# A change to a kernel

A Trainium2 kernel in Tile for eight cores. Each change is traced through the code before it is run; then its result is given, and at the end why.

## The inputs

From the reference program:

~~~python
kernel_name = 'mk_conv_seq_d1_conv_nhwc256_f00ea6'
~~~

The reference program's inputs, by name, type and shape, before any split over the cores:

~~~text
x: bfloat16 [16, 64, 64, 256]
L0_conv_qkv_w: bfloat16 [256, 768]
L0_conv_qkv_b: bfloat16 [768]
L0_conv_proj_w: bfloat16 [256, 256]
L0_conv_proj_b: bfloat16 [256]
L0_conv_n1_w: bfloat16 [256]
L0_conv_n1_b: bfloat16 [256]
L0_conv_n2_w: bfloat16 [256]
L0_conv_n2_b: bfloat16 [256]
L0_conv_mlp_w1: bfloat16 [256, 512]
L0_conv_mlp_b1: bfloat16 [512]
L0_conv_mlp_w2: bfloat16 [512, 256]
L0_conv_mlp_b2: bfloat16 [256]
~~~

## The kernel

This version passes the check below.

~~~python
import numpy as np
import concourse.bass as bass
import concourse.tile as tile
from concourse import mybir
from concourse.libnrt import ArmIdentity
from concourse.kernels.custom_comms.operand import get_peer_info
BF = mybir.dt.bfloat16
F32 = mybir.dt.float32
U16 = mybir.dt.uint16
ACT = mybir.ActivationFunctionType
ALU = mybir.AluOpType
POOL = mybir.EngineType.Pool
SP = mybir.EngineType.SP
NARM = 512
Q0 = [0, 10, 19, 28, 37, 46, 55]
QN = [10, 9, 9, 9, 9, 9, 9]
K0 = [0, 9, 18, 27, 36, 45, 53]
GROUPS = [[0, 1, 2, 3], [4, 5, 6]]
STYPE = [0, 1, 1, 1, 1, 1, 2]
SCALE = 32 ** -0.5
BIG = -30000.0
def input_shard_spec():
    return {"x": (("core_a", "core_b", "hbm"), None, None, None)}
def _rel(s, i):
    return min(max(i - 1, 0), 61) - K0[s]
def _mask_tables():
    left = np.zeros((128, 128), np.float32)
    for r in range(9):
        for a in range(11):
            for b in range(11):
                if not (r <= a <= r + 2):
                    left[r, a * 11 + b] = BIG
                if not (r <= b <= r + 2):
                    left[9 + r, a * 11 + b] = BIG
    offs = {}
    cols = []
    o = 0
    for ty, s in ((0, 0), (1, 1), (2, 6)):
        for gi, g in enumerate(GROUPS):
            offs[(ty, gi)] = o
            for blk in g:
                for i in range(Q0[s], Q0[s] + QN[s]):
                    for j in range(Q0[blk], Q0[blk] + QN[blk]):
                        v = np.zeros(32, np.float32)
                        v[_rel(s, i)] = 1.0
                        v[9 + _rel(blk, j)] = 1.0
                        cols.append(v)
                        o += 1
    right = np.stack(cols, axis=1)
    l4 = np.zeros((128, 128), np.float32)
    r4 = np.zeros((128, o), np.float32)
    for g in range(4):
        l4[32 * g:32 * g + 32] = left[:32]
        r4[32 * g:32 * g + 32] = right
    return l4, r4, offs, o
def kernel(tc, ins, outs):
    nc = tc.nc
    I = {k.replace("L0_conv_", ""): v for k, v in ins.items()}
    x2d = I["x"].rearrange("b h w c -> (b h w) c")
    out2d = outs[0].rearrange("b h w c -> (b h w) c")
    l4, r4, moffs, mtot = _mask_tables()
    l4_d = nc.inline_tensor(l4, name="mask_left")
    r4_d = nc.inline_tensor(r4, name="mask_right")
    eye_d = nc.inline_tensor(np.eye(128, dtype=np.float32), name="eye128")
    log2pa = {}
    for k in range(NARM):
        a = ArmIdentity(k, n=NARM)
        log2pa[(a.node_id_4, a.logical)] = a.pa
    from contextlib import ExitStack
    es = ExitStack()
    with es:
        sb = lambda name, bufs: es.enter_context(tc.sbuf_pool(name=name, bufs=bufs))
        cp = sb("const", 1)
        xp = sb("xp", 2)
        hp = sb("hp", 2)
        ap = sb("ap", 1)
        qkp = sb("qkp", 2)
        vp = sb("vp", 2)
        pp = sb("pp", 2)
        rp = sb("rp", 2)
        tp = sb("tp", 2)
        gp = sb("gp", 2)
        op = sb("op", 2)
        sp = sb("sp", 2)
        psS = es.enter_context(tc.psum_pool(name="psS", bufs=1))
        psO = es.enter_context(tc.psum_pool(name="psO", bufs=1))
        psW = es.enter_context(tc.psum_pool(name="psW", bufs=2))
        xT = [xp.tile([128, 2, 4096], BF, name=f"xT{i}", tag="xT") for i in range(2)]
        def load(img):
            for j in range(4):
                nc.sync.dma_start_transpose(
                    xT[img][:, :, j * 1024:(j + 1) * 1024],
                    x2d[img * 4096 + j * 1024: img * 4096 + (j + 1) * 1024, :],
                )
        def const(shape, dt, name):
            return cp.tile(shape, dt, name=name)
        wqkv_raw = const([128, 2, 768], BF, "wqkv_raw")
        wqkv = const([128, 2, 768], BF, "wqkv")
        wp = const([128, 2, 256], BF, "wp")
        w1_raw = const([128, 2, 512], BF, "w1_raw")
        w1 = const([128, 2, 512], BF, "w1")
        w2 = const([128, 4, 256], BF, "w2")
        vecs = const([128, 18], BF, "vecs")
        vecf = const([128, 18], F32, "vecf")
        b2b = const([128, 2, 256], BF, "b2b")
        ident = const([128, 128], BF, "ident")
        ml = const([128, 128], BF, "ml")
        mr = const([128, mtot], BF, "mr")
        ones = const([128, 32], BF, "ones")
        half = const([128, 1], F32, "half")
        qkb = const([128, 4], F32, "qkb")
        pbe = const([128, 2], F32, "pbe")
        b1e = const([128, 4], F32, "b1e")
        vbb = const([128, 2], BF, "vbb")
        load(0)
        nc.scalar.dma_start(wqkv_raw[:], I["qkv_w"].rearrange("(k p) m -> p k m", p=128))
        nc.scalar.dma_start(wp[:], I["proj_w"].rearrange("(k p) m -> p k m", p=128))
        nc.scalar.dma_start(w1_raw[:], I["mlp_w1"].rearrange("(k p) m -> p k m", p=128))
        nc.scalar.dma_start(w2[:], I["mlp_w2"].rearrange("(k p) m -> p k m", p=128))
        with nc.allow_non_contiguous_dma("small vectors"):
            for nm, c, n in (("n1_w", 0, 2), ("n1_b", 2, 2), ("n2_w", 4, 2), ("n2_b", 6, 2), ("qkv_b", 8, 6), ("proj_b", 14, 2)):
                nc.scalar.dma_start(vecs[:, c:c + n], I[nm].rearrange("(m p) -> p m", p=128))
            b1c = const([128, 4], BF, "b1c")
            nc.scalar.dma_start(b1c[:], I["mlp_b1"].rearrange("(m p) -> p m", p=128))
            for t in range(2):
                nc.scalar.dma_start(b2b[:, t, :], I["mlp_b2"][:].partition_broadcast(128))
        nc.gpsimd.dma_start(ident[:], eye_d[:])
        nc.gpsimd.dma_start(ml[:], l4_d[:])
        nc.gpsimd.dma_start(mr[:], r4_d[:])
        nc.vector.memset(ones[:], 1.0)
        nc.vector.memset(half[:], 0.5)
        nc.vector.tensor_copy(vecf[:, 0:16], vecs[:, 0:16])
        for k in range(2):
            nc.vector.tensor_scalar(wqkv[:, k, :], wqkv_raw[:, k, :], vecf[:, k:k + 1], None, op0=ALU.mult)
            nc.vector.tensor_scalar(w1[:, k, :], w1_raw[:, k, :], vecf[:, 4 + k:5 + k], None, op0=ALU.mult)
        for m in range(6):
            pb = psW.tile([128, 512], F32, name="pw", tag="w")
            for k in range(2):
                nc.tensor.matmul(pb[:, 0:1], wqkv_raw[:, k, m * 128:(m + 1) * 128], vecs[:, 2 + k:3 + k], start=(k == 0), stop=(k == 1))
            if m < 4:
                nc.vector.tensor_tensor(qkb[:, m:m + 1], pb[:, 0:1], vecf[:, 8 + m:9 + m], op=ALU.add)
            else:
                nc.vector.tensor_tensor(vbb[:, m - 4:m - 3], pb[:, 0:1], vecf[:, 8 + m:9 + m], op=ALU.add)
        for m in range(2):
            pb = psW.tile([128, 512], F32, name="pw", tag="w")
            for k in range(2):
                nc.tensor.matmul(pb[:, 0:1], wp[:, k, m * 128:(m + 1) * 128], vbb[:, k:k + 1], start=(k == 0), stop=(k == 1))
            nc.vector.tensor_tensor(pbe[:, m:m + 1], pb[:, 0:1], vecf[:, 14 + m:15 + m], op=ALU.add)
        for m in range(4):
            pb = psW.tile([128, 512], F32, name="pw", tag="w")
            for k in range(2):
                nc.tensor.matmul(pb[:, 0:1], w1_raw[:, k, m * 128:(m + 1) * 128], vecs[:, 6 + k:7 + k], start=(k == 0), stop=(k == 1))
            nc.vector.tensor_tensor(b1e[:, m:m + 1], pb[:, 0:1], b1c[:, m:m + 1], op=ALU.add)
        def asinh(dst, src, t0, n):
            x = src[:, :, t0:t0 + n]
            u = tp.tile([128, 2, 512], F32, name="u", tag="u")
            L = tp.tile([128, 2, 512], BF, name="L", tag="L")
            sg = tp.tile([128, 2, 512], BF, name="sg", tag="sg")
            uu = u[:, :, :n]
            nc.scalar.activation(uu, x, ACT.Square)
            nc.vector.tensor_scalar(uu, uu, 1.0, None, op0=ALU.add)
            nc.gpsimd.tensor_tensor(uu, uu, half[:, 0:1].unsqueeze(2).to_broadcast([128, 2, n]), op=ALU.pow)
            nc.vector.tensor_scalar(sg[:, :, :n].bitcast(U16), x.bitcast(U16), 0x7FFF, None, op0=ALU.bitwise_and)
            nc.vector.tensor_tensor(uu, sg[:, :, :n], uu, op=ALU.add)
            nc.scalar.activation(L[:, :, :n], uu, ACT.Ln)
            sg = tp.tile([128, 2, 512], BF, name="sg2", tag="sg2")
            nc.vector.tensor_scalar(sg[:, :, :n].bitcast(U16), x.bitcast(U16), 0x8000, 0x3F80, op0=ALU.bitwise_and, op1=ALU.bitwise_or)
            nc.gpsimd.tensor_tensor(dst[:, :, t0:t0 + n], L[:, :, :n], sg[:, :, :n], op=ALU.mult)
        def qkv(h1, s):
            Kt = qkp.tile([128, 2, 7, 121], BF, name="Kt", tag="K")
            Qt = qkp.tile([128, 2, 640], BF, name="Qt", tag="Q")
            Vt = vp.tile([128, 7, 256], BF, name="Vt", tag="V")
            Wt = qkp.tile([128, 2, 7, 121], BF, name="Wt", tag="W")
            h1v = h1[:].rearrange("p k (r c) -> p k r c", c=64)
            for k in range(2):
                for b in range(7):
                    nc.gpsimd.tensor_copy(Wt[:, k, b, :].rearrange("p (r c) -> p r c", c=11),
                                          h1v[:, k, K0[s]:K0[s] + 11, K0[b]:K0[b] + 11])
            nq = QN[s] * 64
            hn = nq // 2
            for hh in range(2):
                for b0, nb in ((0, 4), (4, 3)):
                    ps = psW.tile([128, 512], F32, name="pw", tag="w")
                    for k in range(2):
                        nc.tensor.matmul(ps[:, :nb * 121], wqkv[:, k, (2 + hh) * 128:(3 + hh) * 128],
                                         Wt[:, k, b0:b0 + nb, :].rearrange("p b t -> p (b t)"), start=(k == 0), stop=(k == 1))
                    nc.vector.tensor_scalar(Kt[:, hh, b0:b0 + nb, :].rearrange("p b t -> p (b t)"), ps[:, :nb * 121], qkb[:, 2 + hh:3 + hh], None, op0=ALU.add)
                for j in range(2):
                    ps = psW.tile([128, 512], F32, name="pw", tag="w")
                    t0 = Q0[s] * 64 + j * hn
                    for k in range(2):
                        nc.tensor.matmul(ps[:, :hn], wqkv[:, k, hh * 128:(hh + 1) * 128], h1[:, k, t0:t0 + hn], start=(k == 0), stop=(k == 1))
                    nc.vector.tensor_scalar(Qt[:, hh, j * hn:(j + 1) * hn], ps[:, :hn], qkb[:, hh:hh + 1], None, op0=ALU.add)
            for b0 in range(0, 7, 2):
                nb = min(2, 7 - b0)
                ps = psW.tile([128, 512], F32, name="pw", tag="w")
                for b in range(nb):
                    for k in range(2):
                        nc.tensor.matmul(ps[:121, b * 256:(b + 1) * 256], Wt[:, k, b0 + b, :], wqkv[:, k, 512:768], start=(k == 0), stop=(k == 1))
                nc.vector.tensor_copy(Vt[:121, b0:b0 + nb, :], ps[:121, :nb * 256].rearrange("p (b c) -> p b c", b=nb))
            return Qt, Kt, Vt
        def attn(A, s, QKV):
            Qt, Kt, Vt = QKV
            nr = QN[s]
            Qv = Qt[:].rearrange("p h (r c) -> p h r c", c=64)
            Av = A[:].rearrange("p h (r c) -> p h r c", c=64)
            for gi, grp in enumerate(GROUPS):
                offs = {}
                o = 0
                for b in grp:
                    offs[b] = o
                    o += nr * QN[b]
                n = o
                mo = moffs[(STYPE[s], gi)]
                for hh in range(2):
                    S = psS.tile([128, 4, 512], F32, name="S", tag="S")
                    for g in range(4):
                        nc.tensor.matmul(S[:121, g, :n], ml[32 * g:32 * g + 18, :121], mr[32 * g:32 * g + 18, mo:mo + n],
                                         start=True, stop=False, tile_position=(32 * g, 0))
                    for b in grp:
                        w = QN[b]
                        for g in range(4):
                            nc.tensor.matmul(S[:121, g, offs[b]:offs[b] + nr * w],
                                             Kt[32 * g:32 * g + 32, hh, b, :],
                                             Qv[32 * g:32 * g + 32, hh, 0:nr, Q0[b]:Q0[b] + w],
                                             start=False, stop=(b == grp[-1]), tile_position=(32 * g, 0))
                    P = pp.tile([128, 4, 370], BF, name="P", tag="P")
                    nc.scalar.activation(P[:121, :, :n], S[:121, :, :n], ACT.Exp, scale=SCALE)
                    O = psO.tile([128, 512], F32, name="O", tag="O")
                    D = psO.tile([128, 512], F32, name="D", tag="D")
                    for g in range(4):
                        nc.tensor.matmul(D[32 * g:32 * g + 32, :n], ones[:121, :32], P[:121, g, :n],
                                         start=True, stop=True, tile_position=(0, 32 * g))
                    for b in grp:
                        w = QN[b]
                        for g in range(4):
                            nc.tensor.matmul(O[32 * g:32 * g + 32, offs[b]:offs[b] + nr * w],
                                             Vt[:121, b, hh * 128 + 32 * g:hh * 128 + 32 * g + 32],
                                             P[:121, g, offs[b]:offs[b] + nr * w],
                                             start=True, stop=True, tile_position=(0, 32 * g))
                    r = rp.tile([128, 370], F32, name="r", tag="r")
                    nc.scalar.activation(r[:, :n], D[:, :n], ACT.Ln)
                    nc.scalar.activation(r[:, :n], r[:, :n], ACT.Exp, scale=-1.0)
                    lo = 0
                    if gi == 0:
                        lo = nr * 10
                        nc.vector.tensor_tensor(Av[:, hh, Q0[s]:Q0[s] + nr, 0:10],
                                                O[:, :lo].rearrange("p (r c) -> p r c", c=10),
                                                r[:, :lo].rearrange("p (r c) -> p r c", c=10), op=ALU.mult)
                    c0 = 10 if gi == 0 else 37
                    nc.vector.tensor_tensor(
                        Av[:, hh, Q0[s]:Q0[s] + nr, c0:c0 + 27].rearrange("p r (b c) -> p b r c", c=9),
                        O[:, lo:n].rearrange("p (b r c) -> p b r c", b=3, c=9),
                        r[:, lo:n].rearrange("p (b r c) -> p b r c", b=3, c=9), op=ALU.mult)
        def proj(A, xt, t0):
            for m in range(2):
                ps = psW.tile([128, 512], F32, name="pw", tag="w")
                for hh in range(2):
                    nc.tensor.matmul(ps[:], wp[:, hh, m * 128:(m + 1) * 128], A[:, hh, t0:t0 + 512], start=(hh == 0), stop=(hh == 1))
                nc.vector.scalar_tensor_tensor(xt[:, m, t0:t0 + 512], ps[:], pbe[:, m:m + 1], xt[:, m, t0:t0 + 512], op0=ALU.add, op1=ALU.add)
        def mlp(img, h2, xt, t0):
            G = gp.tile([128, 4, 512], BF, name="G", tag="G")
            S = psS.tile([128, 4, 512], F32, name="S", tag="S")
            for m in range(4):
                for k in range(2):
                    nc.tensor.matmul(S[:, m, :], w1[:, k, m * 128:(m + 1) * 128], h2[:, k, t0:t0 + 512], start=(k == 0), stop=(k == 1))
                nc.scalar.activation(G[:, m, :], S[:, m, :], ACT.Gelu, bias=b1e[:, m:m + 1])
            for j in range(2):
                ps = psW.tile([128, 512], F32, name="pw", tag="w")
                for t in range(2):
                    for k in range(4):
                        nc.tensor.matmul(ps[:, t * 256:(t + 1) * 256], G[:, k, j * 256 + t:j * 256 + 256:2], w2[:, k, :], start=(k == 0), stop=False)
                    for c in range(2):
                        nc.tensor.matmul(ps[:, t * 256 + c * 128:t * 256 + (c + 1) * 128],
                                         xt[:, c, t0 + j * 256 + t:t0 + j * 256 + 256:2], ident[:], start=False, stop=(c == 1))
                ot = op.tile([128, 512], BF, name="ot", tag="ot")
                nc.vector.tensor_tensor(ot[:], ps[:], b2b[:].rearrange("p t c -> p (t c)"), op=ALU.add)
                send(img, t0 + j * 256, ot)
        def send(img, tok, ot):
            st = sp.tile([128, 7, 512], BF, name="st", tag="st")
            dst = lambda q: out2d[(q * 2 + img) * 4096 + tok:(q * 2 + img) * 4096 + tok + 256, :].rearrange("(p t) c -> p (t c)", t=2)
            with tc.collective(replica_groups=[list(range(8))], shared_outs=[st[:]], sems=1, alternate_barrier_sems=True) as cc:
                sem = cc.sems[0]
                for arm in tc.SwitchCoreId([POOL, SP], n=NARM):
                    r = arm.logical % 8
                    base = arm.logical - r
                    root = log2pa[(arm.node_id_4, base)]
                    if r != 0:
                        pi = get_peer_info(arm.pa, root)
                        cc.remote_dma(st[:, r - 1, :], ot[:], remote_sem=sem, pid=pi.peer_pid,
                                      routing_id=pi.peer_routing_id, dma_engine_mask=pi.peer_dma_mask)
                    else:
                        tot = sum(bin(get_peer_info(log2pa[(arm.node_id_4, base + q)], arm.pa).peer_dma_mask).count("1") for q in range(1, 8))
                        cc.wait_entry_barrier(synchronizes=[st[:]])
                        cc.wait_inc(sem, tot, acquire=[st[:]])
                        nc.sync.dma_start(dst(0), ot[:])
                        for q in range(1, 8):
                            nc.sync.dma_start(dst(q), st[:, q - 1, :])
        h1 = [None, None]
        def front(img):
            h1[img] = hp.tile([128, 2, 4096], BF, name=f"h1_{img}", tag="h")
            for j in range(8):
                asinh(h1[img], xT[img], j * 512, 512)
        def attention(img):
            A = ap.tile([128, 2, 4096], BF, name=f"A{img}", tag="A")
            for s in range(7):
                attn(A, s, qkv(h1[img], s))
            return A
        def back(img, A):
            h2 = hp.tile([128, 2, 4096], BF, name=f"h2_{img}", tag="h")
            for j in range(8):
                proj(A, xT[img], j * 512)
                asinh(h2, xT[img], j * 512, 512)
            nc.scalar.preload_act_table_set("gelu_and_others")
            for j in range(8):
                mlp(img, h2, xT[img], j * 512)
        SET = "natural_log_exp_and_others"
        nc.scalar.preload_act_table_set(SET)
        front(0)
        load(1)
        A = attention(0)
        front(1)
        back(0, A)
        nc.scalar.preload_act_table_set(SET)
        A = attention(1)
        back(1, A)
~~~

## The check

Each version is built for the chip and then run in the instruction-level simulator with its race detector on. The run must end, and the outputs must be finite and agree with the reference within bounds. A version can fail by a data race, a semaphore race, a deadlock, NaN or inf, wrong values, a read of memory that it has not written, or a refusal by the build. The simulator fills memory that was never written with NaN and refuses most reads of bytes that still belong to an earlier tile. Tile gives a tile its slot at its first write; tiles of one tag take their slots in the order in which the code first writes them, while other ready work may be reordered; a deadlock over slots is found when the kernel is built. The race detector takes semaphore waits and drains, with what follows from them, as order. Queue order serves between TensorE's matmuls and transposes, except in the row-tile case below; on another engine it does not order a compute instruction's write after an earlier compute instruction's read, whatever the distance. It also counts as data races, when nothing orders them, two engines on one PSUM bank and 32-partition quadrant, reads included; two matmuls from different row tiles of one tiling mode into one bank and quadrant; and two Pool instructions in which different Q7 cores both read or both write the same 16 partitions, the cores being counted from each operand's start partition. A wait on an engine's compute instruction covers its earlier compute instructions. Most reads of SBUF or PSUM bytes last written under another tensor's name are refused, padding included.

## Change 1, to the kernel above

~~~diff
--- before.py
+++ after.py
@@ -12,9 +12,9 @@
 POOL = mybir.EngineType.Pool
 SP = mybir.EngineType.SP
 NARM = 512
-Q0 = [0, 10, 19, 28, 37, 46, 55]
-QN = [10, 9, 9, 9, 9, 9, 9]
-K0 = [0, 9, 18, 27, 36, 45, 53]
+Q0 = [0, 9, 18, 27, 36, 45, 54]
+QN = [9, 9, 9, 9, 9, 9, 10]
+K0 = [0, 8, 17, 26, 35, 44, 53]
 GROUPS = [[0, 1, 2, 3], [4, 5, 6]]
 STYPE = [0, 1, 1, 1, 1, 1, 2]
 SCALE = 32 ** -0.5
@@ -70,212 +70,252 @@
     es = ExitStack()
     with es:
         sb = lambda name, bufs: es.enter_context(tc.sbuf_pool(name=name, bufs=bufs))
+        es.enter_context(tc.manual_schedule(engines={mybir.EngineType.Activation}))
         cp = sb("const", 1)
-        xp = sb("xp", 2)
-        hp = sb("hp", 2)
-        ap = sb("ap", 1)
+        xp = sb("xp", 16)
+        hp = sb("hp", 3)
+        h2p = sb("h2p", 4)
         qkp = sb("qkp", 2)
+        wp_ = sb("wp_", 1)
         vp = sb("vp", 2)
         pp = sb("pp", 2)
         rp = sb("rp", 2)
         tp = sb("tp", 2)
-        gp = sb("gp", 2)
+        gp = sb("gp", 4)
         op = sb("op", 2)
         sp = sb("sp", 2)
         psS = es.enter_context(tc.psum_pool(name="psS", bufs=1))
         psO = es.enter_context(tc.psum_pool(name="psO", bufs=1))
         psW = es.enter_context(tc.psum_pool(name="psW", bufs=2))
-        xT = [xp.tile([128, 2, 4096], BF, name=f"xT{i}", tag="xT") for i in range(2)]
+        xT = [[xp.tile([128, 2, 512], BF, name=f"xT{i}_{j}", tag="xT") for j in range(8)] for i in range(2)]
         def load(img):
-            for j in range(4):
-                nc.sync.dma_start_transpose(
-                    xT[img][:, :, j * 1024:(j + 1) * 1024],
-                    x2d[img * 4096 + j * 1024: img * 4096 + (j + 1) * 1024, :],
-                )
+            for j in range(8):
+                nc.sync.dma_start_transpose(xT[img][j][:], x2d[img * 4096 + j * 512: img * 4096 + (j + 1) * 512, :])
         def const(shape, dt, name):
             return cp.tile(shape, dt, name=name)
-        wqkv_raw = const([128, 2, 768], BF, "wqkv_raw")
+        wqkv_raw = gp.tile([128, 2, 768], BF, name="wqkv_raw", tag="G")
+        w1_raw = gp.tile([128, 2, 512], BF, name="w1_raw", tag="G")
         wqkv = const([128, 2, 768], BF, "wqkv")
         wp = const([128, 2, 256], BF, "wp")
-        w1_raw = const([128, 2, 512], BF, "w1_raw")
         w1 = const([128, 2, 512], BF, "w1")
         w2 = const([128, 4, 256], BF, "w2")
         vecs = const([128, 18], BF, "vecs")
         vecf = const([128, 18], F32, "vecf")
+        b1c = const([128, 4], BF, "b1c")
         b2b = const([128, 2, 256], BF, "b2b")
         ident = const([128, 128], BF, "ident")
         ml = const([128, 128], BF, "ml")
         mr = const([128, mtot], BF, "mr")
         ones = const([128, 32], BF, "ones")
-        half = const([128, 1], F32, "half")
-        qkb = const([128, 4], F32, "qkb")
+        qkb = const([128, 2], F32, "qkb")
         pbe = const([128, 2], F32, "pbe")
         b1e = const([128, 4], F32, "b1e")
         vbb = const([128, 2], BF, "vbb")
+        SET = "natural_log_exp_and_others"
         load(0)
-        nc.scalar.dma_start(wqkv_raw[:], I["qkv_w"].rearrange("(k p) m -> p k m", p=128))
-        nc.scalar.dma_start(wp[:], I["proj_w"].rearrange("(k p) m -> p k m", p=128))
-        nc.scalar.dma_start(w1_raw[:], I["mlp_w1"].rearrange("(k p) m -> p k m", p=128))
-        nc.scalar.dma_start(w2[:], I["mlp_w2"].rearrange("(k p) m -> p k m", p=128))
+        nc.scalar.preload_act_table_set(SET)
         with nc.allow_non_contiguous_dma("small vectors"):
+            nc.scalar.dma_start(wqkv_raw[:], I["qkv_w"].rearrange("(k p) m -> p k m", p=128))
             for nm, c, n in (("n1_w", 0, 2), ("n1_b", 2, 2), ("n2_w", 4, 2), ("n2_b", 6, 2), ("qkv_b", 8, 6), ("proj_b", 14, 2)):
                 nc.scalar.dma_start(vecs[:, c:c + n], I[nm].rearrange("(m p) -> p m", p=128))
-            b1c = const([128, 4], BF, "b1c")
-            nc.scalar.dma_start(b1c[:], I["mlp_b1"].rearrange("(m p) -> p m", p=128))
+            nc.gpsimd.dma_start(ml[:], l4_d[:])
+            nc.gpsimd.dma_start(mr[:], r4_d[:])
+            nc.gpsimd.dma_start(ident[:], eye_d[:])
+            nc.sync.dma_start(wp[:], I["proj_w"].rearrange("(k p) m -> p k m", p=128))
+            nc.sync.dma_start(w1_raw[:], I["mlp_w1"].rearrange("(k p) m -> p k m", p=128))
+            nc.sync.dma_start(w2[:], I["mlp_w2"].rearrange("(k p) m -> p k m", p=128))
+            nc.sync.dma_start(b1c[:], I["mlp_b1"].rearrange("(m p) -> p m", p=128))
             for t in range(2):
-                nc.scalar.dma_start(b2b[:, t, :], I["mlp_b2"][:].partition_broadcast(128))
-        nc.gpsimd.dma_start(ident[:], eye_d[:])
-        nc.gpsimd.dma_start(ml[:], l4_d[:])
-        nc.gpsimd.dma_start(mr[:], r4_d[:])
+                nc.sync.dma_start(b2b[:, t, :], I["mlp_b2"][:].partition_broadcast(128))
+        load(1)
         nc.vector.memset(ones[:], 1.0)
-        nc.vector.memset(half[:], 0.5)
         nc.vector.tensor_copy(vecf[:, 0:16], vecs[:, 0:16])
         for k in range(2):
             nc.vector.tensor_scalar(wqkv[:, k, :], wqkv_raw[:, k, :], vecf[:, k:k + 1], None, op0=ALU.mult)
-            nc.vector.tensor_scalar(w1[:, k, :], w1_raw[:, k, :], vecf[:, 4 + k:5 + k], None, op0=ALU.mult)
-        for m in range(6):
+        def fold_bias(dst, w, m, src, add):
             pb = psW.tile([128, 512], F32, name="pw", tag="w")
             for k in range(2):
-                nc.tensor.matmul(pb[:, 0:1], wqkv_raw[:, k, m * 128:(m + 1) * 128], vecs[:, 2 + k:3 + k], start=(k == 0), stop=(k == 1))
-            if m < 4:
-                nc.vector.tensor_tensor(qkb[:, m:m + 1], pb[:, 0:1], vecf[:, 8 + m:9 + m], op=ALU.add)
-            else:
-                nc.vector.tensor_tensor(vbb[:, m - 4:m - 3], pb[:, 0:1], vecf[:, 8 + m:9 + m], op=ALU.add)
-        for m in range(2):
-            pb = psW.tile([128, 512], F32, name="pw", tag="w")
+                nc.tensor.matmul(pb[:, 0:1], w[:, k, m * 128:(m + 1) * 128], src[k], start=(k == 0), stop=(k == 1))
+            nc.vector.tensor_tensor(dst, pb[:, 0:1], add, op=ALU.add)
+        def fold1():
+            n1b = [vecs[:, 2 + k:3 + k] for k in range(2)]
+            for m in range(2):
+                fold_bias(qkb[:, m:m + 1], wqkv_raw, m, n1b, vecf[:, 8 + m:9 + m])
+            for m in range(2):
+                fold_bias(vbb[:, m:m + 1], wqkv_raw, 4 + m, n1b, vecf[:, 12 + m:13 + m])
+        def fold2():
             for k in range(2):
-                nc.tensor.matmul(pb[:, 0:1], wp[:, k, m * 128:(m + 1) * 128], vbb[:, k:k + 1], start=(k == 0), stop=(k == 1))
-            nc.vector.tensor_tensor(pbe[:, m:m + 1], pb[:, 0:1], vecf[:, 14 + m:15 + m], op=ALU.add)
-        for m in range(4):
-            pb = psW.tile([128, 512], F32, name="pw", tag="w")
-            for k in range(2):
-                nc.tensor.matmul(pb[:, 0:1], w1_raw[:, k, m * 128:(m + 1) * 128], vecs[:, 6 + k:7 + k], start=(k == 0), stop=(k == 1))
-            nc.vector.tensor_tensor(b1e[:, m:m + 1], pb[:, 0:1], b1c[:, m:m + 1], op=ALU.add)
-        def asinh(dst, src, t0, n):
-            x = src[:, :, t0:t0 + n]
-            u = tp.tile([128, 2, 512], F32, name="u", tag="u")
-            L = tp.tile([128, 2, 512], BF, name="L", tag="L")
-            sg = tp.tile([128, 2, 512], BF, name="sg", tag="sg")
-            uu = u[:, :, :n]
-            nc.scalar.activation(uu, x, ACT.Square)
-            nc.vector.tensor_scalar(uu, uu, 1.0, None, op0=ALU.add)
-            nc.gpsimd.tensor_tensor(uu, uu, half[:, 0:1].unsqueeze(2).to_broadcast([128, 2, n]), op=ALU.pow)
-            nc.vector.tensor_scalar(sg[:, :, :n].bitcast(U16), x.bitcast(U16), 0x7FFF, None, op0=ALU.bitwise_and)
-            nc.vector.tensor_tensor(uu, sg[:, :, :n], uu, op=ALU.add)
-            nc.scalar.activation(L[:, :, :n], uu, ACT.Ln)
-            sg = tp.tile([128, 2, 512], BF, name="sg2", tag="sg2")
-            nc.vector.tensor_scalar(sg[:, :, :n].bitcast(U16), x.bitcast(U16), 0x8000, 0x3F80, op0=ALU.bitwise_and, op1=ALU.bitwise_or)
-            nc.gpsimd.tensor_tensor(dst[:, :, t0:t0 + n], L[:, :, :n], sg[:, :, :n], op=ALU.mult)
-        def qkv(h1, s):
+                nc.vector.tensor_scalar(w1[:, k, :], w1_raw[:, k, :], vecf[:, 4 + k:5 + k], None, op0=ALU.mult)
+            for m in range(2):
+                fold_bias(pbe[:, m:m + 1], wp, m, [vbb[:, k:k + 1] for k in range(2)], vecf[:, 14 + m:15 + m])
+            for m in range(4):
+                fold_bias(b1e[:, m:m + 1], w1_raw, m, [vecs[:, 6 + k:7 + k] for k in range(2)], b1c[:, m:m + 1])
+        class Asinh:
+            def __init__(self, dst, src, before=None):
+                self.dst, self.src, self.before = dst, src, before
+            def prep(self):
+                if self.before:
+                    self.before()
+                self.u = tp.tile([128, 2, 512], F32, name="u", tag="u")
+                nc.gpsimd.tensor_tensor(self.u[:], self.src[:], self.src[:], op=ALU.mult)
+            def p1(self):
+                u, x = self.u, self.src
+                nc.scalar.activation(u[:], u[:], ACT.Ln, bias=1.0)
+                nc.scalar.activation(u[:], u[:], ACT.Exp, scale=0.5)
+                sg = tp.tile([128, 2, 512], BF, name="sg", tag="sg")
+                nc.vector.tensor_scalar(sg[:].bitcast(U16), x[:].bitcast(U16), 0x7FFF, None, op0=ALU.bitwise_and)
+                nc.vector.tensor_tensor(u[:], sg[:], u[:], op=ALU.add)
+            def p2(self):
+                u, x = self.u, self.src
+                sg = tp.tile([128, 2, 512], BF, name="sg", tag="sg")
+                d = self.dst
+                L = tp.tile([128, 2, 512], BF, name="L", tag="L")
+                nc.scalar.activation(L[:], u[:], ACT.Ln)
+                nc.vector.tensor_scalar(sg[:].bitcast(U16), x[:].bitcast(U16), 0x8000, 0x3F80, op0=ALU.bitwise_and, op1=ALU.bitwise_or)
+                v = lambda t: t[:].rearrange("p k (r c) -> p k r c", c=64)
+                nc.gpsimd.tensor_tensor(d, v(L), v(sg), op=ALU.mult)
+        big = lambda nm: hp.tile([128, 64, 2, 64], BF, name=nm, tag="h")
+        h1 = [None, None]
+        A = [None, None]
+        H2 = {}
+        G = {}
+        def a1(img, j):
+            return Asinh(h1[img][:, 8 * j:8 * j + 8].rearrange("p r k c -> p k r c"), xT[img][j])
+        def proj(img, j):
+            for m in range(2):
+                ps = psW.tile([128, 512], F32, name="pw", tag="w")
+                for hh in range(2):
+                    nc.tensor.matmul(ps[:].rearrange("p (r c) -> p r c", c=64), wp[:, hh, m * 128:(m + 1) * 128],
+                                     A[img][:, 8 * j:8 * j + 8, hh, :], start=(hh == 0), stop=(hh == 1))
+                xt = xT[img][j]
+                nc.vector.scalar_tensor_tensor(xt[:, m, :], ps[:], pbe[:, m:m + 1], xt[:, m, :], op0=ALU.add, op1=ALU.add)
+        def a2(img, j):
+            H2[img, j] = h = h2p.tile([128, 2, 512], BF, name=f"h2_{img}_{j}", tag="h2")
+            return Asinh(h[:].rearrange("p k (r c) -> p k r c", c=64), xT[img][j], before=lambda: proj(img, j))
+        def qkv(img, s):
+            hv = h1[img]
             Kt = qkp.tile([128, 2, 7, 121], BF, name="Kt", tag="K")
             Qt = qkp.tile([128, 2, 640], BF, name="Qt", tag="Q")
             Vt = vp.tile([128, 7, 256], BF, name="Vt", tag="V")
-            Wt = qkp.tile([128, 2, 7, 121], BF, name="Wt", tag="W")
-            h1v = h1[:].rearrange("p k (r c) -> p k r c", c=64)
-            for k in range(2):
-                for b in range(7):
-                    nc.gpsimd.tensor_copy(Wt[:, k, b, :].rearrange("p (r c) -> p r c", c=11),
-                                          h1v[:, k, K0[s]:K0[s] + 11, K0[b]:K0[b] + 11])
-            nq = QN[s] * 64
-            hn = nq // 2
-            for hh in range(2):
-                for b0, nb in ((0, 4), (4, 3)):
-                    ps = psW.tile([128, 512], F32, name="pw", tag="w")
-                    for k in range(2):
-                        nc.tensor.matmul(ps[:, :nb * 121], wqkv[:, k, (2 + hh) * 128:(3 + hh) * 128],
-                                         Wt[:, k, b0:b0 + nb, :].rearrange("p b t -> p (b t)"), start=(k == 0), stop=(k == 1))
-                    nc.vector.tensor_scalar(Kt[:, hh, b0:b0 + nb, :].rearrange("p b t -> p (b t)"), ps[:, :nb * 121], qkb[:, 2 + hh:3 + hh], None, op0=ALU.add)
-                for j in range(2):
-                    ps = psW.tile([128, 512], F32, name="pw", tag="w")
-                    t0 = Q0[s] * 64 + j * hn
-                    for k in range(2):
-                        nc.tensor.matmul(ps[:, :hn], wqkv[:, k, hh * 128:(hh + 1) * 128], h1[:, k, t0:t0 + hn], start=(k == 0), stop=(k == 1))
-                    nc.vector.tensor_scalar(Qt[:, hh, j * hn:(j + 1) * hn], ps[:, :hn], qkb[:, hh:hh + 1], None, op0=ALU.add)
-            for b0 in range(0, 7, 2):
-                nb = min(2, 7 - b0)
+            Wt = wp_.tile([128, 2, 7, 121], BF, name="Wt", tag="W")
+            work = []
+            def window(b):
+                nc.gpsimd.tensor_copy(Wt[:, :, b, :].rearrange("p k (r c) -> p k r c", c=11),
+                                      hv[:, K0[s]:K0[s] + 11, :, K0[b]:K0[b] + 11].rearrange("p r k c -> p k r c"))
+            def kproj(hh, b0, nb):
+                ps = psW.tile([128, 512], F32, name="pw", tag="w")
+                for k in range(2):
+                    nc.tensor.matmul(ps[:, :nb * 121], wqkv[:, k, (2 + hh) * 128:(3 + hh) * 128],
+                                     Wt[:, k, b0:b0 + nb, :].rearrange("p b t -> p (b t)"), start=(k == 0), stop=(k == 1))
+                nc.vector.tensor_copy(Kt[:, hh, b0:b0 + nb, :].rearrange("p b t -> p (b t)"), ps[:, :nb * 121])
+            def qproj(hh, r0, nr):
+                ps = psW.tile([128, 512], F32, name="pw", tag="w")
+                for k in range(2):
+                    nc.tensor.matmul(ps[:, :nr * 64].rearrange("p (r c) -> p r c", c=64), wqkv[:, k, hh * 128:(hh + 1) * 128],
+                                     hv[:, Q0[s] + r0:Q0[s] + r0 + nr, k, :], start=(k == 0), stop=(k == 1))
+                nc.vector.tensor_scalar(Qt[:, hh, r0 * 64:(r0 + nr) * 64], ps[:, :nr * 64], qkb[:, hh:hh + 1], None, op0=ALU.add)
+            def vproj(b0, nb):
                 ps = psW.tile([128, 512], F32, name="pw", tag="w")
                 for b in range(nb):
                     for k in range(2):
                         nc.tensor.matmul(ps[:121, b * 256:(b + 1) * 256], Wt[:, k, b0 + b, :], wqkv[:, k, 512:768], start=(k == 0), stop=(k == 1))
                 nc.vector.tensor_copy(Vt[:121, b0:b0 + nb, :], ps[:121, :nb * 256].rearrange("p (b c) -> p b c", b=nb))
-            return Qt, Kt, Vt
-        def attn(A, s, QKV):
-            Qt, Kt, Vt = QKV
-            nr = QN[s]
-            Qv = Qt[:].rearrange("p h (r c) -> p h r c", c=64)
-            Av = A[:].rearrange("p h (r c) -> p h r c", c=64)
-            for gi, grp in enumerate(GROUPS):
-                offs = {}
+            def w4():
+                for b in range(7):
+                    window(b)
+            n2 = QN[s] - 5
+            work = [w4,
+                    lambda: (qproj(0, 0, 5), qproj(0, 5, n2)),
+                    lambda: (kproj(0, 0, 4), kproj(0, 4, 3)),
+                    lambda: (vproj(0, 2), vproj(2, 2)),
+                    lambda: (vproj(4, 2), vproj(6, 1)),
+                    lambda: (qproj(1, 0, 5), qproj(1, 5, n2)),
+                    lambda: (kproj(1, 0, 4), kproj(1, 4, 3))]
+            return (Qt, Kt, Vt), work
+        class HG:
+            def __init__(self, img, s, gi, hh, QKV):
+                self.img, self.s, self.gi, self.hh = img, s, gi, hh
+                self.Qt, self.Kt, self.Vt = QKV
+                self.grp = GROUPS[gi]
+                self.nr = QN[s]
+                self.offs = {}
                 o = 0
-                for b in grp:
-                    offs[b] = o
-                    o += nr * QN[b]
-                n = o
-                mo = moffs[(STYPE[s], gi)]
-                for hh in range(2):
-                    S = psS.tile([128, 4, 512], F32, name="S", tag="S")
+                for b in self.grp:
+                    self.offs[b] = o
+                    o += self.nr * QN[b]
+                self.n = o
+            def scores(self):
+                n, nr, hh, offs = self.n, self.nr, self.hh, self.offs
+                mo = moffs[(STYPE[self.s], self.gi)]
+                Qv = self.Qt[:].rearrange("p h (r c) -> p h r c", c=64)
+                self.S = S = psS.tile([128, 4, 512], F32, name="S", tag="S")
+                for g in range(4):
+                    nc.tensor.matmul(S[:121, g, :n], ml[32 * g:32 * g + 18, :121], mr[32 * g:32 * g + 18, mo:mo + n],
+                                     start=True, stop=False, tile_position=(32 * g, 0))
+                for b in self.grp:
+                    w = QN[b]
                     for g in range(4):
-                        nc.tensor.matmul(S[:121, g, :n], ml[32 * g:32 * g + 18, :121], mr[32 * g:32 * g + 18, mo:mo + n],
-                                         start=True, stop=False, tile_position=(32 * g, 0))
-                    for b in grp:
-                        w = QN[b]
-                        for g in range(4):
-                            nc.tensor.matmul(S[:121, g, offs[b]:offs[b] + nr * w],
-                                             Kt[32 * g:32 * g + 32, hh, b, :],
-                                             Qv[32 * g:32 * g + 32, hh, 0:nr, Q0[b]:Q0[b] + w],
-                                             start=False, stop=(b == grp[-1]), tile_position=(32 * g, 0))
-                    P = pp.tile([128, 4, 370], BF, name="P", tag="P")
-                    nc.scalar.activation(P[:121, :, :n], S[:121, :, :n], ACT.Exp, scale=SCALE)
-                    O = psO.tile([128, 512], F32, name="O", tag="O")
-                    D = psO.tile([128, 512], F32, name="D", tag="D")
+                        nc.tensor.matmul(S[:121, g, offs[b]:offs[b] + nr * w],
+                                         self.Kt[32 * g:32 * g + 32, hh, b, :],
+                                         Qv[32 * g:32 * g + 32, hh, 0:nr, Q0[b]:Q0[b] + w],
+                                         start=False, stop=(b == self.grp[-1]), tile_position=(32 * g, 0))
+            def exp(self):
+                n = self.n
+                self.P = P = pp.tile([128, 4, 360], BF, name="P", tag="P")
+                nc.scalar.activation(P[:121, :, :n], self.S[:121, :, :n], ACT.Exp, scale=SCALE)
+            def pv(self):
+                n, nr, hh, offs, P = self.n, self.nr, self.hh, self.offs, self.P
+                self.O = O = psO.tile([128, 512], F32, name="O", tag="O")
+                self.D = D = psO.tile([128, 512], F32, name="D", tag="D")
+                for g in range(4):
+                    nc.tensor.matmul(D[32 * g:32 * g + 32, :n], ones[:121, :32], P[:121, g, :n],
+                                     start=True, stop=True, tile_position=(0, 32 * g))
+                for b in self.grp:
+                    w = QN[b]
                     for g in range(4):
-                        nc.tensor.matmul(D[32 * g:32 * g + 32, :n], ones[:121, :32], P[:121, g, :n],
+                        nc.tensor.matmul(O[32 * g:32 * g + 32, offs[b]:offs[b] + nr * w],
+                                         self.Vt[:121, b, hh * 128 + 32 * g:hh * 128 + 32 * g + 32],
+                                         P[:121, g, offs[b]:offs[b] + nr * w],
                                          start=True, stop=True, tile_position=(0, 32 * g))
-                    for b in grp:
-                        w = QN[b]
-                        for g in range(4):
-                            nc.tensor.matmul(O[32 * g:32 * g + 32, offs[b]:offs[b] + nr * w],
-                                             Vt[:121, b, hh * 128 + 32 * g:hh * 128 + 32 * g + 32],
-                                             P[:121, g, offs[b]:offs[b] + nr * w],
-                                             start=True, stop=True, tile_position=(0, 32 * g))
-                    r = rp.tile([128, 370], F32, name="r", tag="r")
-                    nc.scalar.activation(r[:, :n], D[:, :n], ACT.Ln)
-                    nc.scalar.activation(r[:, :n], r[:, :n], ACT.Exp, scale=-1.0)
-                    lo = 0
-                    if gi == 0:
-                        lo = nr * 10
-                        nc.vector.tensor_tensor(Av[:, hh, Q0[s]:Q0[s] + nr, 0:10],
-                                                O[:, :lo].rearrange("p (r c) -> p r c", c=10),
-                                                r[:, :lo].rearrange("p (r c) -> p r c", c=10), op=ALU.mult)
-                    c0 = 10 if gi == 0 else 37
-                    nc.vector.tensor_tensor(
-                        Av[:, hh, Q0[s]:Q0[s] + nr, c0:c0 + 27].rearrange("p r (b c) -> p b r c", c=9),
-                        O[:, lo:n].rearrange("p (b r c) -> p b r c", b=3, c=9),
-                        r[:, lo:n].rearrange("p (b r c) -> p b r c", b=3, c=9), op=ALU.mult)
-        def proj(A, xt, t0):
-            for m in range(2):
-                ps = psW.tile([128, 512], F32, name="pw", tag="w")
-                for hh in range(2):
-                    nc.tensor.matmul(ps[:], wp[:, hh, m * 128:(m + 1) * 128], A[:, hh, t0:t0 + 512], start=(hh == 0), stop=(hh == 1))
-                nc.vector.scalar_tensor_tensor(xt[:, m, t0:t0 + 512], ps[:], pbe[:, m:m + 1], xt[:, m, t0:t0 + 512], op0=ALU.add, op1=ALU.add)
-        def mlp(img, h2, xt, t0):
-            G = gp.tile([128, 4, 512], BF, name="G", tag="G")
+            def norm(self):
+                n, nr, hh, s, O = self.n, self.nr, self.hh, self.s, self.O
+                r = rp.tile([128, 360], F32, name="r", tag="r")
+                nc.scalar.activation(r[:, :n], self.D[:, :n], ACT.Ln)
+                nc.scalar.activation(r[:, :n], r[:, :n], ACT.Exp, scale=-1.0)
+                rows = A[self.img][:, Q0[s]:Q0[s] + nr, hh]
+                runs = [(0, 4)] if self.gi == 0 else [(4, 2), (6, 1)]
+                for b0, nb in runs:
+                    w, lo = QN[b0], self.offs[b0]
+                    hi = lo + nb * nr * w
+                    src = lambda t: t[:, lo:hi].rearrange("p (b r c) -> p b r c", b=nb, c=w)
+                    nc.vector.tensor_tensor(rows[:, :, Q0[b0]:Q0[b0] + nb * w].rearrange("p r (b c) -> p b r c", c=w),
+                                            src(O), src(r), op=ALU.mult)
+        def mlp1(img, j):
+            g = gp.tile([128, 4, 512], BF, name="G", tag="G")
             S = psS.tile([128, 4, 512], F32, name="S", tag="S")
+            h2 = H2[img, j]
             for m in range(4):
                 for k in range(2):
-                    nc.tensor.matmul(S[:, m, :], w1[:, k, m * 128:(m + 1) * 128], h2[:, k, t0:t0 + 512], start=(k == 0), stop=(k == 1))
-                nc.scalar.activation(G[:, m, :], S[:, m, :], ACT.Gelu, bias=b1e[:, m:m + 1])
-            for j in range(2):
-                ps = psW.tile([128, 512], F32, name="pw", tag="w")
-                for t in range(2):
-                    for k in range(4):
-                        nc.tensor.matmul(ps[:, t * 256:(t + 1) * 256], G[:, k, j * 256 + t:j * 256 + 256:2], w2[:, k, :], start=(k == 0), stop=False)
-                    for c in range(2):
-                        nc.tensor.matmul(ps[:, t * 256 + c * 128:t * 256 + (c + 1) * 128],
-                                         xt[:, c, t0 + j * 256 + t:t0 + j * 256 + 256:2], ident[:], start=False, stop=(c == 1))
-                ot = op.tile([128, 512], BF, name="ot", tag="ot")
-                nc.vector.tensor_tensor(ot[:], ps[:], b2b[:].rearrange("p t c -> p (t c)"), op=ALU.add)
-                send(img, t0 + j * 256, ot)
+                    nc.tensor.matmul(S[:, m, :], w1[:, k, m * 128:(m + 1) * 128], h2[:, k, :], start=(k == 0), stop=(k == 1))
+                nc.scalar.activation(g[:, m, :], S[:, m, :], ACT.Gelu, bias=b1e[:, m:m + 1])
+            G[img, j] = g
+        def gelu_batch(img, js):
+            nc.scalar.preload_act_table_set("gelu_and_others")
+            for j in js:
+                mlp1(img, j)
+            nc.scalar.preload_act_table_set(SET)
+        def mlp2(img, j, i):
+            g, xt = G[img, j], xT[img][j]
+            ps = psW.tile([128, 512], F32, name="pw", tag="w")
+            for t in range(2):
+                for k in range(4):
+                    nc.tensor.matmul(ps[:, t * 256:(t + 1) * 256], g[:, k, i * 256 + t:i * 256 + 256:2], w2[:, k, :], start=(k == 0), stop=False)
+                for c in range(2):
+                    nc.tensor.matmul(ps[:, t * 256 + c * 128:t * 256 + (c + 1) * 128],
+                                     xt[:, c, i * 256 + t:i * 256 + 256:2], ident[:], start=False, stop=(c == 1))
+            ot = op.tile([128, 512], BF, name="ot", tag="ot")
+            nc.vector.tensor_tensor(ot[:], ps[:], b2b[:].rearrange("p t c -> p (t c)"), op=ALU.add)
+            send(img, j * 512 + i * 256, ot)
         def send(img, tok, ot):
             st = sp.tile([128, 7, 512], BF, name="st", tag="st")
             dst = lambda q: out2d[(q * 2 + img) * 4096 + tok:(q * 2 + img) * 4096 + tok + 256, :].rearrange("(p t) c -> p (t c)", t=2)
@@ -296,31 +336,119 @@
                         nc.sync.dma_start(dst(0), ot[:])
                         for q in range(1, 8):
                             nc.sync.dma_start(dst(q), st[:, q - 1, :])
-        h1 = [None, None]
-        def front(img):
-            h1[img] = hp.tile([128, 2, 4096], BF, name=f"h1_{img}", tag="h")
-            for j in range(8):
-                asinh(h1[img], xT[img], j * 512, 512)
-        def attention(img):
-            A = ap.tile([128, 2, 4096], BF, name=f"A{img}", tag="A")
-            for s in range(7):
-                attn(A, s, qkv(h1[img], s))
-            return A
-        def back(img, A):
-            h2 = hp.tile([128, 2, 4096], BF, name=f"h2_{img}", tag="h")
-            for j in range(8):
-                proj(A, xT[img], j * 512)
-                asinh(h2, xT[img], j * 512, 512)
-            nc.scalar.preload_act_table_set("gelu_and_others")
-            for j in range(8):
-                mlp(img, h2, xT[img], j * 512)
-        SET = "natural_log_exp_and_others"
-        nc.scalar.preload_act_table_set(SET)
-        front(0)
-        load(1)
-        A = attention(0)
-        front(1)
-        back(0, A)
-        nc.scalar.preload_act_table_set(SET)
-        A = attention(1)
-        back(1, A)
+        class Fill:
+            def __init__(self, units):
+                self.todo = [*units]
+                self.half = False
+                self.ready = False
+            def step(self):
+                if not self.todo:
+                    return
+                unit = self.todo[0]
+                if not self.half:
+                    if not self.ready:
+                        unit.prep()
+                    unit.p1()
+                    self.half = True
+                    self.ready = False
+                    if len(self.todo) > 1:
+                        self.todo[1].prep()
+                        self.ready = True
+                else:
+                    unit.p2()
+                    self.half = False
+                    self.todo.pop(0)
+            def add(self, units):
+                first = not self.todo
+                self.todo += units
+                if self.todo and not self.ready and not (self.half and len(self.todo) < 2):
+                    self.todo[1 if self.half else 0].prep()
+                    self.ready = True
+            def drain(self, n=99):
+                while self.todo and n:
+                    self.step()
+                    n -= 1
+        fill = Fill([])
+        h1[0] = big("h1_0")
+        fill.add([a1(0, 0), a1(0, 1), a1(0, 2)])
+        fill.drain(1)
+        fold1()
+        fill.drain()
+        A[0] = big("A0")
+        h1[1] = big("h1_1")
+        units = {}
+        for s in range(5):
+            units[s] = [(a1, 0, s + 3)]
+            units[7 + s] = [(a1, 1, s + 3)]
+        units[5] = [(a1, 1, 0)]
+        units[6] = [(a1, 1, 1), (a1, 1, 2)]
+        units[7] += [(a2, 0, 0)]
+        units[8] += [(a2, 0, 1), (a2, 0, 2)]
+        units[9] += [(a2, 0, 3)]
+        units[10] += [(a2, 0, 4)]
+        units[11] += [(a2, 0, 5), (a2, 0, 6)]
+        units[12] = [(a2, 0, 7)]
+        units[13] = []
+        gelu_after = {9: (0, range(0, 4)), 12: (0, range(4, 8))}
+        pieces = {10: [(0, 0, 0), (0, 0, 1), (0, 1, 0)], 11: [(0, 1, 1), (0, 2, 0), (0, 2, 1)],
+                  12: [(0, 3, 0), (0, 3, 1)], 13: [(0, 4, 0), (0, 4, 1), (0, 5, 0), (0, 5, 1)]}
+        nxt, work = qkv(0, 0)
+        for w in work:
+            w()
+        hgs = []
+        prev = None
+        cur = [HG(0, 0, gi, hh, nxt) for hh in range(2) for gi in range(2)]
+        cur[0].scores()
+        for g in range(14):
+            img, s = divmod(g, 7)
+            if g == 7:
+                A[1] = big("A1")
+                fold2()
+            if g + 1 < 14:
+                nxt, work = qkv(*divmod(g + 1, 7))
+                work[0]()
+                work = work[1:]
+                after = [HG(*divmod(g + 1, 7), gi, hh, nxt) for hh in range(2) for gi in range(2)]
+            else:
+                work, after = [], []
+            fill.add([f(a, b) for f, a, b in units[g]])
+            steps = 2 * len(units[g])
+            pcs = [*pieces.get(g, [])]
+            wq = [*work]
+            for i in range(4):
+                hg = cur[i]
+                hg.exp()
+                if i < 3:
+                    cur[i + 1].scores()
+                elif after:
+                    while wq:
+                        wq.pop(0)()
+                    after[0].scores()
+                if prev:
+                    prev.norm()
+                hg.pv()
+                prev = hg
+                for _ in range(2):
+                    if wq and i < 3:
+                        wq.pop(0)()
+                if pcs:
+                    mlp2(*pcs.pop(0))
+                k = (steps * (i + 1)) // 4 - (steps * i) // 4
+                fill.drain(k)
+            cur = after
+            if g in gelu_after:
+                im, js = gelu_after[g]
+                gelu_batch(im, js)
+        prev.norm()
+        mlp2(0, 6, 0)
+        mlp2(0, 6, 1)
+        mlp2(0, 7, 0)
+        mlp2(0, 7, 1)
+        last = None
+        for js in (range(0, 2), range(2, 5), range(5, 8)):
+            fill.add([a2(1, j) for j in js])
+            fill.drain()
+            gelu_batch(1, js)
+            for j in js:
+                mlp2(1, j, 0)
+                mlp2(1, j, 1)
~~~

### Trace

1. Hunks in order.
 - `Q0`, `QN`, `K0`: the ten-row query block moves from first to last; window starts become 0, 8, 17, 26, 35, 44, 53.
 - `manual_schedule` for Activation; `xp` 16 slots of [128, 2, 512], `hp` 3 slots, new `h2p` (4) and `wp_` (1), `gp` 4.
 - `xT` becomes 8 tiles per image; `load` issues 8 transposes; both images load early.
 - `wqkv_raw` and `w1_raw` move to tag G; `half` goes; `qkb` shrinks to 2; the K bias goes.
 - Bias folding is split into `fold1` and `fold2`.
 - `Asinh` is split into `prep`, `p1` and `p2`, with the root through Ln and Exp.
 - h1 and A are [128, 64, 2, 64], all of tag h. `qkv` returns a work list, `HG` splits attention, and the MLP is split into `mlp1` and `mlp2`.
 - `Fill` and a 14-stage main loop replace `front`, `attention` and `back`.
 - The collective in `send` is unchanged.

2. Mask tables. For s=1, i=9..17, `_rel` gives 8-8=0 up to 16-8=8. For s=5, i=45..53 gives 44-44=0 up to 8. For s=6, i=54..63 gives 0 up to 61-53=8. For s=0 it runs 0, 0, 1..7. All values lie in 0..8, and s=1..5 share one pattern, so `STYPE` holds. The widest group is 10 rows * 36 columns = 360, which matches P and r at 360; group 1 is at most 10*28=280.

3. Norm runs. Group 0 is `(0, 4)` with w=9. Group 1 is `(4, 2)` with w=9, then `(6, 1)` with w=10 at columns 54..63. Columns 0..63 are all written, so A is complete per row.

4. Dropped K bias. It adds q·b to every score of one query, a constant over keys, which the softmax cancels. The values stay the same.

5. PSUM. psS takes 4 banks, psO 2, psW 2: 8 in all. `hg.exp()` reads S before `cur[i + 1].scores()` takes the single S slot, and `prev.norm()` reads O and D before `hg.pv()` takes theirs. Program order on those tags has no cycle with the fixed Activation order.

6. Tag G has 4 slots. `wqkv_raw` is last read in `fold1` and `w1_raw` in `fold2` at g=7, ahead of the first batch at g=9. The batch at g=12 needs tiles (0,0)..(0,3) released; their `mlp2` pieces sit at g=10, 11 and 12 and are popped inside the loop, before `gelu_batch`. The tail batches of 2, 3 and 3 each follow the matching `mlp2` calls. No cycle appears.

7. Tag u has 2 slots: one unit in progress plus one prepared, since `step` prepares `todo[1]` only after `todo[0].p1()`. `add` on an empty list prepares one. The h2 tag has 4 slots: tiles 0..3 are read at g=9, and 4..7 come at g=10 to 12. That fits.

8. Tag h has 3 slots, first written in the order h1_0, A0, h1_1, A1. A1 reuses h1_0's slot. The last reader of h1_0 is `qkv(0, 6)`, traced at g=5, while A1 is first written at g=7. That ordering closes the slot question.

9. Who writes each h1 row before the window copies read it? Block j holds rows 8j..8j+7. Before the loop, blocks 0, 1 and 2 are drained, so rows 0..23 exist. In the loop, `work[0]()` (seven window copies) comes before `fill.add([f(a, b) for f, a, b in units[g]])`, and the drains total `steps`, so each stage finishes exactly its own units.
 - g=0 reads for s=1: rows 8..18, present.
 - g=1 reads for s=2: rows 17..27, needing block 3, which `units[0]` wrote.
 - g=2: rows 26..36, needing block 4 from `units[1]`.
 - g=5 reads for s=6: rows 53..63, needing block 7 from `units[4]`.
 Image 0 is sound.

10. Image 1, same question. `units[5] = [(a1, 1, 0)]` writes only rows 0..7 of h1_1. `units[6] = [(a1, 1, 1), (a1, 1, 2)]` writes rows 8..23 during g=6. At g=6 the prefetch is `qkv(*divmod(7, 7))`, that is `qkv(1, 0)`, and `work[0]()` runs at once. `window` reads `hv[:, K0[s]:K0[s] + 11, :, ...]` with `K0[0]`=0: rows 0..10. Rows 8, 9 and 10 belong to block 1, whose writing `p2` is traced later in the same stage.

11. Could an earlier fill have run block 1? At g=5 the list holds one unit with two steps, and `len(self.todo) > 1` is false, so not even `prep` of block 1 runs; `prep` would only write u anyway. Could Tile's ordering rescue it? Dependencies follow the order in which the code issues accesses, so the later write to rows 8..10 becomes a write after the read. Could another tile have filled those bytes? h1_1 is the third tile in three slots, so its slot is fresh. The Pool copies therefore read three rows that nothing has written, under any schedule.

12. Rest of image 1. At g=6 the `qproj(0, 5, 4)` call reads rows 5..8. It is popped at i=0, before that step's `fill.drain(1)`, so row 8 is also unwritten there. At g=7 rows 8..18 are present; at g=8 rows 17..27 need block 3 from `units[7]`, which is done.

13. `proj(0, 0)` is prepared at g=7 after `prev.norm()` closes A0 and after `fold2` fills `pbe`; this place is sound.

14. Weighing. One fault stands: the window copy for image 1, strip 0, reads rows 8..10 of h1_1 before block 1 is computed. It is certain on every schedule. Those bytes hold the simulator's NaN fill, so NaN would follow into K, V and the output, but the unwritten read comes first. The forecast is a failure as a read of never-written memory.

Verdict before the run: it reads memory that it has not written, or goes out of bounds (chance of passing: 4 in 100).

### Result

The version deadlocked.

~~~text
concourse.bass_interp.DeadlockException: Deadlock detected!
Tile S_3066 (needed by I-3067, InstMatmult from kernel.py::299) is waiting for a slot of tag 'S' (without tag= or offset=, a tile's tag is its name) of pool 'psS' (bufs=1); all of that tag's slots are held by S_3016.
If the tiles on a line above must be live at the same time, raise bufs= for their tag or give some of them another tag.
Core 0, ins I-3068, InstMatmult from kernel.py::299 deadlocked waiting for instruction I-3067, InstMatmult from kernel.py::299 to start in instruction I-3068
Core 0, ins I-3069, InstActivation from kernel.py::300 deadlocked waiting for instruction I-3068, InstMatmult from kernel.py::299 to complete in instruction I-3069
Core 0, ins I-3070, InstMatmult from kernel.py::299 deadlocked waiting for instruction I-3069, InstActivation from kernel.py::300 to complete in instruction I-3070
Core 0, ins I-3071, InstMatmult from kernel.py::299 deadlocked waiting for instruction I-3069, InstActivation from kernel.py::300 to complete in instruction I-3071
Core 0, ins I-3071, InstMatmult from kernel.py::299 deadlocked waiting for instruction I-3070, InstMatmult from kernel.py::299 to start in instruction I-3071
Core 0, ins I-3072, InstActivation from kernel.py::300 deadlocked waiting for instruction I-3071, InstMatmult from kernel.py::299 to complete in instruction I-3072
Core 0, ins I-3072, InstActivation from kernel.py::300 deadlocked waiting for instruction I-3069, InstActivation from kernel.py::300 to start in instruction I-3072
Core 0, ins I-3074, InstMatmult from kernel.py::299 deadlocked waiting for instruction
~~~

## Trying a fix

The message says that S_3066, needed by the matmul I-3067 at line 299, waits for the only slot of tag S, held by S_3016; the cut chain alternates matmuls and activations, likely those of `mlp1`. At g=9, i=3, `after[0].scores()` fills the slot. `gelu_batch` then asks for it through `mlp1`, but the holder's reader, `hg.exp()`, comes only at g=10, and `manual_schedule` puts that Exp behind every Gelu. Step 5 missed this cycle; g=12 repeats it. A repair must issue the prefetched scores after the batch. PSUM's 8 banks are all taken, so a second S slot has no room. Step 10's unwritten rows 8 to 10 of h1_1 are a separate fault: block 1 has to be computed ahead of the reads of `qkv(1, 0)`, here at g=5.

~~~diff
--- before.py
+++ after.py
@@ -381,6 +381,6 @@
             units[s] = [(a1, 0, s + 3)]
             units[7 + s] = [(a1, 1, s + 3)]
-        units[5] = [(a1, 1, 0)]
-        units[6] = [(a1, 1, 1), (a1, 1, 2)]
+        units[5] = [(a1, 1, 0), (a1, 1, 1)]
+        units[6] = [(a1, 1, 2)]
         units[7] += [(a2, 0, 0)]
         units[8] += [(a2, 0, 1), (a2, 0, 2)]
@@ -424,5 +424,6 @@
                     while wq:
                         wq.pop(0)()
-                    after[0].scores()
+                    if g not in gelu_after:
+                        after[0].scores()
                 if prev:
                     prev.norm()
@@ -440,4 +441,5 @@
                 im, js = gelu_after[g]
                 gelu_batch(im, js)
+                after[0].scores()
         prev.norm()
         mlp2(0, 6, 0)
~~~

At g=9 and g=12 the last `exp` frees S, the Gelu tiles take it in turn, and the next scores follow before their Exp. Both stages have a successor, so `after[0]` exists. Blocks 0 and 1 of h1_1 are complete before `qkv(1, 0)`, and block 2 before `qkv(1, 1)`. No tile or slot is added. The remaining risk is a further fault that the early deadlock hid; the recounted tags G, h, h2, u, K and V show none. Chance of passing: 80 in 100.

The patched version passed the check.

The run confirms the two moves together: the build completes and the outputs agree, though not on a chip. No run tested the `units` hunk or the scores hunks alone. The patch cures the cycle by issuing the next scores only after the batches at g=9 and g=12. "A repair must issue the prefetched scores after the batch" is too strict: issuing the next stage's first exp before the batch would also break the cycle, but no run tried it. "behind every Gelu" is too wide: that Exp follows the g=9 batch's Gelus, not later ones.

## Why change 1 failed

The rule that decides the case is this: with one slot of a tag and one engine in fixed order, the reader that frees a tile must not stand, on that engine, behind an instruction that needs the next tile. It comes from the slot rule that the message states and from the Activation order that `manual_schedule` sets in the code.

Before the change each S was read right behind its own matmuls in the code, and no scores were issued ahead of an MLP.

The rule for the second fault: of the writes to its rows, a read waits only for those that the code issues before it, so rows that are written only later in the code are read unwritten.

On a chip. The build stops while the instructions are being ordered, so no program exists and nothing reaches a chip.

The trace in hindsight. Step 5 went wrong. For tag S it tested only `hg.exp()` against `cur[i + 1].scores()` and concluded "no cycle with the fixed Activation order". It left out the `after[0].scores()` branch and the third user of the tag, `S = psS.tile([128, 4, 512], F32, name="S", tag="S")` in `mlp1`. Step 6 examined the batches for tag G only.

The second fault, steps 10 to 12, holds on recount, but no run showed it: the build of the failing version stopped first, and the patched version has `(a1, 1, 1)` in `units[5]`. Step 14 counted one fault where there were two and ranked that read first, although a deadlock over slots is found at build, before any read.

To carry over. When work that shares a one-slot tag is moved across stages and one engine's order is fixed by hand, list every writer and reader of that tag in code order. Check that each tile's last reader precedes the next tile's first consumer on that engine.
